# A change to a kernel

A Trainium2 kernel in raw Bass. Each change is traced through the code before it is run; then its result is given, and at the end why.

## The inputs

The reference program's inputs, by name, type and shape:

~~~text
L0_attn_a_hidden_states: float32 [2, 1024, 256]
L0_attn_a_Wq: float32 [256, 256]
L0_attn_a_bq: float32 [256]
L0_attn_a_Wk: float32 [256, 256]
L0_attn_a_bk: float32 [256]
L0_attn_a_Wv: float32 [256, 256]
L0_attn_a_bv: float32 [256]
L0_attn_a_Wo: float32 [256, 256]
L0_attn_a_bo: float32 [256]
L0_attn_b_wq: float32 [256, 256]
L0_attn_b_wk: float32 [256, 64]
L0_attn_b_wv: float32 [256, 64]
L0_attn_b_wo: float32 [256, 256]
L0_ffn_w_gate: float32 [256, 1024]
L0_ffn_w_up: float32 [256, 1024]
L0_ffn_w_down: float32 [1024, 256]
~~~

## The kernel

This version passes the check below. Parts that the changes do not touch are left out, as marked.

~~~python
from contextlib import ExitStack
import concourse.bass as bass
from concourse import mybir
F32 = mybir.dt.float32
BF16 = mybir.dt.bfloat16
ALU = mybir.AluOpType
ACT = mybir.ActivationFunctionType
AX = mybir.AxisListType
P = 128
BATCH, SEQ, D = 2, 1024, 256
TOKENS = BATCH * SEQ
TILES = TOKENS // P
BT = SEQ // P
DK = D // P
HEADS, HD = 32, 8
KV_HEADS = 8
WINDOW = 128
MASK = -10000000000.0
SCALE = 1.0 / float(HD) ** 0.5
EPS = 1e-5
INNER = 1024
BANK = 512
HALF = SEQ // BANK
GH = 4
GPB = HEADS // GH
GROUPS = BATCH * GPB
PARTS = 3
BLOCKS = 6
RUNS = ((0, 3), (3, 2), (5, 1))
ROWS = HD * BLOCKS
MROW = ROWS + 8
PAR = 64
UNITS = HALF * BT
CHUNKS = GH * BT
CPH = CHUNKS // HALF
LAG = 2
PRING = 4
BAND_AT = 7 * P
AREA = 23552
TWO_ONES = (1.0019378662109375, -1.0058441162109375)
VW = 32
def masked_blocks(unit):
    qh, kt = divmod(unit, BT)
    return [(kind, kt + kind - qh * (BANK // P)) for kind in (0, 1)
            if kt + kind < BT and (kt + kind) // (BANK // P) == qh]
def chunk_of(c):
    qh, r = divmod(c, CPH)
    head, qt = divmod(r, BT // HALF)
    return qh, head, qt
SLOTS = GH * UNITS + HALF
S_BANKS = (0, 1, 7)
def slot_of(u, head, ahead=True):
    return 1 + GH * u + head + (u > LAG) + (u > BT + LAG and ahead)
def turn_slot(g, qh):
    if qh:
        return GH * (LAG + 1) + 1
    return 0 if isinstance(g, int) and g == 0 else GH * (BT + LAG + 1) + 2 - SLOTS
MASKED_UNITS = [u for u in range(UNITS) if masked_blocks(u)]
MPG = len(MASKED_UNITS)
def hybrid_kernel(nc, x_in, wq_a, bq_a, wk_a, bk_a, wv_a, bv_a, wo_a, bo_a,
                  wq_b, wk_b, wv_b, wo_b, w_gate, w_up, w_down, out):
    ctx = ExitStack()
    with ctx:
        def sb(name, shape, dt=F32):
            return ctx.enter_context(nc.sbuf_tensor(name, shape, dt))
        def sem(name):
            return ctx.enter_context(nc.semaphore(name))
        def dram(name, shape, dt):
            return nc.dram_tensor(name, shape, dt, kind="Internal").ap()
# ... lines 70 to 107 left out
        def carve(at, shape, dt):
            n = 1
            for size in shape:
                n *= size
            end = at + n * (4 if dt == F32 else 2) // 4
            assert end <= AREA, end
            v = area[:, at:end]
            if dt != F32:
                v = v.bitcast(dt)
            names = "abcd"[:len(shape)]
            return v.rearrange("p (" + " ".join(names) + ") -> p " + " ".join(names),
                               **dict(zip(names, shape))), end
# ... lines 120 to 131 left out
        q_max_end = at
        hid, at = carve(0, [2, INNER // P, BANK], F32)
        gated, at = carve(at, [2, BANK], F32)
        mag, at = carve(at, [4, BANK], F32)
        wins, at = carve(at, [6, BANK], BF16)
# ... lines 137 to 147 left out
        psum = ctx.enter_context(nc.psum_tensor("psum", [P, 8, BANK], F32))
        PV_BANK = 6
# ... lines 150 to 164 left out
        area_set = sem("area_set")
# ... lines 166 to 178 left out
        x_biased, x_attended, x_fed = sem("x_biased"), sem("x_attended"), sem("x_fed")
        gate_ready, up_ready, silu_done, hid_done, mag_done, wins_done, tally_done, tally2_done, sparse_done, down_ready = (
            sem(s) for s in ("gate_ready", "up_ready", "silu_done", "hid_done", "mag_done", "wins_done",
                             "tally_done", "tally2_done", "sparse_done", "down_ready"))
        QUARTERS = [
            [(0, 0, P), (1, 0, P), (0, 1, P), (1, 1, P)],
            [(0, 0, P), (1, 0, KV_HEADS * HD), (0, 1, P)],
        ]
        PCH = [2 * len(q) for q in QUARTERS]
        PBASE = [0, BATCH * PCH[0]]
        VCH = [BT // 2, 1]
        VBASE = [0, BATCH * VCH[0]]
        O_BANKS = [(2, 3), (4, 5), (6, 7), (6, 7)]
        SD = 16 * len(RUNS)
        NQ = [len(q) for q in QUARTERS]
        QBASE = [0, BATCH * NQ[0]]
        w_a = [[wqkvo[0], wqkvo[1], wqkvo[2], wqkvo[3]], [wqo_b[0], wkv_b[0], wkv_b[1], wqo_b[1]]]
        STACK_DMAS = 64
        SLOT = [0, 1, 2, 3, 0, 1, 2, 3] + [0, 1, 0, 2, 3, 1]
        def stored(slot, pairs):
            return SD * SLOT[:pairs].count(slot)
        def loads(G, buf):
            return STACK_DMAS // 2 * (G - buf) + STACK_DMAS
        block = ctx.enter_context(nc.Block())
        @block.sync
        def _(sp):
# ... lines 205 to 220 left out
            def store_stacks(a, b):
                for j, (w, m, rows) in enumerate(QUARTERS[a]):
# ... lines 223 to 225 left out
                    for q_part, (blk, many) in enumerate(RUNS):
                        if w == 0:
                            src = parts[SLOT[n]][0:rows, q_part:q_part + 1, :].to_broadcast((rows, many, SEQ))
                        else:
                            src = parts[SLOT[n]][0:rows, 0:many, :]
                        to = slice(blk, blk + many)
                        if a == 1 and w == 1:
                            dst = k_stacks_b[b * GPB:(b + 1) * GPB, :, to, :].rearrange("g d k t -> (g d) k t")
                        else:
                            stacks = ((q_stacks, k_stacks), (q_stacks_b, None))[a][w]
                            dst = stacks[g0:g0 + P // HD // GH, :, :, to, :].rearrange("g h d k t -> (g h d) k t")
                        sp.dma_start(dst, src).then_inc(stacks_stored[SLOT[n]], 16)
                    if b == 0 and j == 1:
                        for i in (SLOT[n - 1], SLOT[n]):
                            sp.wait_ge(stacks_stored[i], stored(i, n + 1))
# ... lines 241 to 243 left out
            def load_max_rows(a, g, buf):
                for row_half in range(2):
# ... lines 246 to 250 left out
                    if a == 0:
                        sp.dma_start(k_max[lo:lo + ROWS, buf, :, :],
                                     k_stacks[g, :, :, :, keys].rearrange(
                                         "a d k t -> (d k) a t")).then_inc(max_loaded[buf], 16)
                    else:
                        sp.dma_start(k_max[lo:lo + ROWS, buf, 0, :],
                                     k_stacks_b[g, :, :, keys].rearrange("d k t -> (d k) t")
                                     ).then_inc(max_loaded[buf], 16)
            def load_st_rows(a, g, buf):
                for par in range(2):
                    lo = PAR * par
                    qs = (q_stacks, q_stacks_b)[a]
                    sp.dma_start(q_st[lo:lo + ROWS, buf, :, :],
                                 qs[g, par::2].rearrange("a d k t -> (d k) a t")).then_inc(st_loaded[buf], 16)
                    if a == 0:
                        sp.dma_start(k_st[lo:lo + ROWS, buf, :, :],
                                     k_stacks[g, par::2].rearrange("a d k t -> (d k) a t")).then_inc(st_loaded[buf], 16)
                    else:
                        sp.dma_start(k_st[lo:lo + ROWS, buf, 0, :],
                                     k_stacks_b[g].rearrange("d k t -> (d k) t")).then_inc(st_loaded[buf], 16)
            def load_max_stack(a, g, buf):
                if not isinstance(g, int) or g >= 2 or a:
                    sp.wait_ge(max_ready, CHUNKS * (GROUPS * a + g - 1))
                load_max_rows(a, g, buf)
            def load_st_stack(a, g, buf):
                if not isinstance(g, int) or g >= 2 or a:
                    sp.wait_ge(st_ready, GH * UNITS * (GROUPS * a + g - 1))
                load_st_rows(a, g, buf)
# ... lines 279 to 291 left out
            def store_ctx(a, g, qh):
                sp.wait_ge(ctx_copied, HALF * (GROUPS * a + g) + qh + 1)
                sp.dma_start(ctx_rows[a][g, :, :, qh * BANK:(qh + 1) * BANK], ctx_sb[:, qh, :]).then_inc(ctx_stored, 16)
            def group(a, g, buf, first=False, ahead=2):
                if ahead >= 1:
                    load_st_stack(a, g + 1, 1 - buf)
                if ahead >= 2:
                    load_max_stack(a, g + 2, buf)
                if not first:
                    store_ctx(a, g - 1, 1)
                move_max(a, g, buf, 1)
                store_ctx(a, g, 0)
                if ahead >= 1:
                    move_max(a, g + 1, 1 - buf, 0)
            def store_inverses(a, b):
                sp.dma_start(sums[:, b, :],
                             ctx_rows[a][b * GPB:(b + 1) * GPB, :, HD, :].rearrange(
                                 "g i (s c) -> g i s c", c=2 * P)).then_inc(sums_loaded, 16)
                sp.wait_ge(isums_ready, BATCH * a + b + 1)
                sp.dma_start(inv_rows[a][b].rearrange("h (s c) -> h s c", c=2 * P),
                             isums[:, b, :]).then_inc(inv_stored, 16)
                sp.wait_ge(inv_stored, 16 * (BATCH * a + b + 1))
# ... lines 314 to 361 left out
        def _(pe):
            def norm_transpose(k, b):
                n = 2 * k + b
                for tp in range(BT // 2):
                    pe.wait_ge(ln_xn, BT * n + 2 * tp + 2)
                    if 4 * n + tp >= 2:
                        pe.wait_ge(ln_evac, 4 * n + tp - 1)
                    for t in range(2):
                        for d in range(DK):
                            mm = pe.transpose(psum[:, 6 + tp % 2, (t * DK + d) * P:(t * DK + d + 1) * P],
                                              xn[:, 2 * tp + t, d * P:(d + 1) * P], ident[:])
                    mm.then_inc(ln_tr, 1)
            def project(a, b):
                pe.wait_ge(w_loaded[a], 64)
                pe.wait_ge(ln_evac, 4 * (4 * a + b) + 4)
                if a == 1:
                    pe.wait_ge(hid_done, 28 + 4 * b)
                for j, (w, m, rows) in enumerate(QUARTERS[a]):
                    for half in range(HALF):
                        n = PBASE[a] + b * PCH[a] + 2 * j + half
                        if n >= 4:
                            pe.wait_ge(rest_done, n - 3)
                        for k in range(DK):
                            mm = pe.matmul(psum[0:rows, n % 4, :], w_a[a][w][:, k, m * P:m * P + rows],
                                           xnT[:, k, b * SEQ + half * BANK:b * SEQ + (half + 1) * BANK],
                                           start=(k == 0), stop=(k == DK - 1))
                        mm.then_inc(proj_ready, 1)
                if a == 1:
                    pe.wait_ge(x_fed, 6 + 2 * b)
                width = (D, KV_HEADS * HD)[a]
                per = BANK // width
                for v in range(VCH[a]):
                    n = VBASE[a] + b * VCH[a] + v
                    if n >= 2:
                        pe.wait_ge(v_done, n - 1)
                    for t in range(per):
                        tok = b * SEQ + (v * per + t) * P
                        for k in range(DK):
                            mm = pe.matmul(psum[:, 4 + n % 2, t * width:(t + 1) * width], xnT[:, k, tok:tok + P],
                                           w_a[a][2][:, k, :], start=(k == 0), stop=(k == DK - 1))
                    mm.then_inc(v_ready, 1)
            def max_scores(a, g, buf, c):
# ... lines 404 to 409 left out
                for half in (1, 0):
                    lo = PAR * half
                    mm = pe.matmul(psum[:, 2 + 2 * (c % 2) + half, :],
                                   q_max[lo:lo + PAR, buf, head, tile * P:(tile + 1) * P],
                                   k_max[lo:lo + PAR, buf, 0 if a else head, :], start=True, stop=True)
                mm.then_inc(max_ready, 1)
            def turn_max(a, g, qh):
                n = HALF * (GROUPS * a + g) + qh
                pe.wait_ge(mparts_ready, n + 1)
                slot = SLOTS * (GROUPS * a + g) + turn_slot(g, qh)
                if slot >= len(S_BANKS):
                    pe.wait_ge(slot_used, slot - len(S_BANKS) + 1)
                bank = psum[:, S_BANKS[slot % len(S_BANKS)], :].bitcast(BF16)
                pe.transpose(bank[0:CPH * PARTS, 0:P], mparts[:, qh].rearrange("p a c i -> p (a c i)"),
                             ident_bf[:]).then_inc(mT_ready, 1)
            def scores(a, g, buf, u, head, ahead):
                qh, kt = divmod(u, BT)
                slot = SLOTS * (GROUPS * a + g) + slot_of(u, head, ahead)
                if head == 0 and u == 0:
                    pe.wait_ge(st_loaded[buf], loads(GROUPS * a + g, buf))
                if head == 0 and kt == 0:
                    pe.wait_ge(mrow_loaded, 32 * (HALF * (GROUPS * a + g) + qh + 1))
                if slot >= len(S_BANKS):
                    pe.wait_ge(slot_used, slot - len(S_BANKS) + 1)
                lo = PAR * (head % 2)
                pe.matmul(psum[:, S_BANKS[slot % len(S_BANKS)], :],
                          k_st[lo:lo + PAR, buf, 0 if a else head // 2, kt * P:(kt + 1) * P],
                          q_st[lo:lo + PAR, buf, head // 2, qh * BANK:(qh + 1) * BANK],
                          start=True, stop=True).then_inc(st_ready, 1)
            def times_v(a, g, buf, u, part, ahead):
                qh, kt = divmod(u, BT)
                if part == 0:
                    if a == 1 and u in MASKED_UNITS:
                        pe.wait_ge(masked, MPG * g + MASKED_UNITS.index(u) + 1)
                    else:
                        pe.wait_ge(slot_used, SLOTS * (GROUPS * a + g) + slot_of(u, GH - 1, ahead) + 1)
                    if u == 0:
                        pe.wait_ge(vaug_ready, GROUPS * a + g + 1)
                    if kt == 0 and HALF * (GROUPS * a + g) + qh:
                        pe.wait_ge(ctx_copied, HALF * (GROUPS * a + g) + qh)
                cols = slice(part * BANK // 2, (part + 1) * BANK // 2)
                for head in range(GH):
                    mm = pe.matmul(psum[head * VW:(head + 1) * VW, PV_BANK, cols], vaug[:, buf, kt, head, :],
                                   probs[:, u % PRING, head, cols], start=(kt == 0 and part == 0),
                                   stop=(kt == BT - 1), skip_group_check=True)
                if part == 1:
                    mm.then_inc(pv_done, 1)
            def group(a, g, buf, first=False, ahead=True):
                for u in range(UNITS):
                    if u == LAG + 1:
                        turn_max(a, g, 1)
                    if u == BT + LAG + 1 and ahead:
                        turn_max(a, g + 1, 0)
                    if not ahead and u >= UNITS - BT:
                        project_tile(a, u - (UNITS - BT))
                    v = (u - LAG) % UNITS
                    of = (a, g, buf, v) if u >= LAG else (a, g - 1, 1 - buf, v)
                    for step in range(2):
                        scores(a, g, buf, u, 2 * step, ahead)
                        if ahead:
                            max_scores(a, g + 1, 1 - buf, 2 * u + step)
                        if u < LAG and first:
                            scores(a, g, buf, u, 2 * step + 1, ahead)
                        elif v % BT:
                            scores(a, g, buf, u, 2 * step + 1, ahead)
                            times_v(*of, step, ahead or u < LAG)
                        else:
                            if step:
                                times_v(*of, 0, ahead or u < LAG)
                                times_v(*of, 1, ahead or u < LAG)
                            scores(a, g, buf, u, 2 * step + 1, ahead)
            def project_tile(a, tile):
                c, t = divmod(tile, 4)
                pair = t // 2
                if t == 0:
                    pe.wait_ge(ctxn_ready, 4 * a + c + 1)
                if c == 3 and t % 2 == 0:
                    pe.wait_ge(x_attended, 8 * a + 4 + pair + 1)
                for m in range(DK):
                    mm = pe.matmul(psum[:, O_BANKS[c][pair], t % 2 * D:(t % 2 + 1) * D],
                                   ctxn[:, c % 2, m, t * P:(t + 1) * P], w_a[a][3][:, m, :],
                                   start=(m == 0), stop=(m == DK - 1))
                if t % 2:
                    mm.then_inc(o_ready, 1)
            def project_out(a, c):
                for t in range(4):
                    project_tile(a, 4 * c + t)
            def gate_up(f, c, h):
                pe.wait_ge(ln_evac, 4 * (2 * (2 * f + 1) + c // HALF) + 4)
                if f == 0 and c == 3 and h == 1:
                    pe.wait_ge(rest_done, PBASE[1] + PCH[1])
                for r in range(4):
                    n = 32 * f + 8 * c + 4 * h + r
                    cols = slice(h * 4 * P + r, (h + 1) * 4 * P, 4)
                    for w, base, done in ((wg, 0, gate_ready), (wu, 2, up_ready)):
                        if n >= 2:
                            pe.wait_ge(hid_done, n - 1)
                        for k in range(DK):
                            mm = pe.matmul(psum[:, base + r % 2, :], w[:, k, cols],
                                           xnT[:, k, c * BANK:(c + 1) * BANK], start=(k == 0), stop=(k == DK - 1))
                        mm.then_inc(done, 1)
            def down(f, c, first=0, last=INNER // P - 1):
                half = INNER // P // 2
                pe.wait_ge(sparse_done, 8 * f + 2 * c + last // half + 1)
                if f == 0 and c == 3 and first == 0:
                    pe.wait_ge(v_done, VBASE[1] + VCH[1])
                for pair in range(2):
                    if c and first == 0:
                        pe.wait_ge(x_fed, 8 * f + 2 * (c - 1) + pair + 1)
                    for t in range(2):
                        tok = (2 * pair + t) * P
                        to = psum[:, 4 + 2 * pair + t, 0:D] if c == 3 else psum[:, 4 + pair, t * D:(t + 1) * D]
                        for i in range(first, last + 1):
                            mm = pe.matmul(to, hid[:, c % 2, i, tok:tok + P], wd[:, i, :],
                                           start=(i == 0), stop=(i == INNER // P - 1))
                    if last == INNER // P - 1:
                        mm.then_inc(down_ready, 1)
            def attend(a):
                pe.wait_ge(rest_done, PBASE[a] + BATCH * PCH[a])
                pe.wait_ge(v_done, VBASE[a] + BATCH * VCH[a])
                for c in range(CHUNKS):
                    if c == CPH + 3:
                        turn_max(a, 0, 0)
                    max_scores(a, 0, 0, c)
                group(a, 0, 0, first=True)
                for i in range(0, (GROUPS - 2) // 2):
                    group(a, 2 * i + 1, 1)
                    group(a, 2 * i + 2, 0)
                group(a, GROUPS - 1, 1, ahead=False)
                for u in range(UNITS - LAG, UNITS):
                    for part in range(2):
                        times_v(a, GROUPS - 1, 1, u, part, False)
            pe.wait_ge(const_ready, 1)
            for b in range(BATCH):
                norm_transpose(0, b)
            for b in range(BATCH):
                project(0, b)
            for a in range(2):
                attend(a)
                pe.wait_ge(ctx_copied, HALF * GROUPS * (a + 1))
                norm_transpose(2 * a + 1, 0)
                if a == 0:
                    pe.wait_ge(wf_loaded, 48)
                gate_up(a, 0, 0)
                gate_up(a, 0, 1)
                project_out(a, 2)
                gate_up(a, 1, 0)
                project_out(a, 3)
                down(a, 0)
                gate_up(a, 1, 1)
                norm_transpose(2 * a + 1, 1)
                gate_up(a, 2, 0)
                down(a, 1)
                gate_up(a, 2, 1)
                gate_up(a, 3, 0)
                down(a, 2)
                if a == 0:
                    norm_transpose(2, 0)
                    project(1, 0)
                gate_up(a, 3, 1)
                down(a, 3, last=INNER // P // 2 - 1)
                down(a, 3, first=INNER // P // 2)
                if a == 0:
                    norm_transpose(2, 1)
                    project(1, 1)
        @block.scalar
        def _(act):
            def norm(k, b):
                n = 2 * k + b
                act.wait_ge(ln_mv, n + 1)
                if n == 0:
                    act.wait_ge(const_ready, 1)
                act.activation(std[:], mv[:, :, 1], ACT.Sqrt, bias=eps[:]).then_inc(ln_sd, 1)
            def copy_transposed(k, b):
                n = 2 * k + b
                for tp in range(BT // 2):
                    act.wait_ge(ln_tr, 4 * n + tp + 1)
                    act.copy(xnT[:, :, (b * BT + 2 * tp) * P:(b * BT + 2 * tp + 2) * P].rearrange(
                        "p d (t c) -> p d t c", t=2),
                        psum[:, 6 + tp % 2, :].rearrange("p (t d c) -> p d t c", t=2, d=DK)).then_inc(ln_evac, 1)
            def split(a, b):
                for i in range(PCH[a] + 1):
                    if i < PCH[a]:
                        j, half = divmod(i, HALF)
                        w, m, rows = QUARTERS[a][j]
                        n, s = PBASE[a] + b * PCH[a] + i, QBASE[a] + b * NQ[a] + j
                        if SLOT[s] in SLOT[:s] and half == 0:
                            act.wait_ge(stacks_stored[SLOT[s]], stored(SLOT[s], s))
                        act.wait_ge(proj_ready, n + 1)
                        dst = parts[SLOT[s]][0:rows, 0, half * BANK:(half + 1) * BANK]
                        if a == 0:
                            act.activation(dst, psum[0:rows, n % 4, :], ACT.Identity,
                                           bias=bqk[:, w, m:m + 1]).then_inc(hi_done, 1)
                        else:
                            act.copy(dst, psum[0:rows, n % 4, :]).then_inc(hi_done, 1)
                    if i:
                        j, half = divmod(i - 1, HALF)
                        w, m, rows = QUARTERS[a][j]
                        n, s = PBASE[a] + b * PCH[a] + i - 1, QBASE[a] + b * NQ[a] + j
                        act.wait_ge(rest_done, n + 1)
                        act.copy(parts[SLOT[s]][0:rows, 1, half * BANK:(half + 1) * BANK],
                                 resid[0:rows, n % 2, :]).then_inc(mid_done, 1)
            def exps(a, g, u, ahead):
                G = GROUPS * a + g
                if not isinstance(g, int) or UNITS * G + u >= PRING:
                    act.wait_ge(pv_done, UNITS * G + u - PRING + 1)
                for head in range(GH):
                    act.wait_ge(st_ready, GH * (UNITS * G + u) + head + 1)
                    act.activation(probs[:, u % PRING, head, :],
                                   psum[:, S_BANKS[slot_of(u, head, ahead) % len(S_BANKS)], :], ACT.Exp,
                                   scale=SCALE).then_inc(slot_used, 1)
            def copy_turned(a, g, qh):
                n = HALF * (GROUPS * a + g) + qh
                act.wait_ge(mT_ready, n + 1)
                if not isinstance(g, int) or n >= 2:
                    act.wait_ge(mrow_stored, 16 * (n - 1))
                bank = psum[:, S_BANKS[turn_slot(g, qh) % len(S_BANKS)], :].bitcast(BF16)
                act.copy(mT[:, qh, :], bank[0:CPH * PARTS, 0:P]).then_inc(slot_used, 1)
            def copy_ctx(a, g, qh):
                n = HALF * (GROUPS * a + g) + qh
                act.wait_ge(pv_done, UNITS * (GROUPS * a + g) + (qh + 1) * BT)
                if not isinstance(g, int) or n >= 2:
                    act.wait_ge(ctx_stored, 16 * (n - 1))
                act.copy(ctx_sb[:, qh, :], psum[:, PV_BANK, :]).then_inc(ctx_copied, 1)
            def group(a, g, first=False, ahead=True):
                for u in range(UNITS):
                    if u == LAG and not first:
                        copy_ctx(a, g - 1, 1)
                    if u == BT + LAG:
                        copy_ctx(a, g, 0)
                    if u == LAG + 1:
                        copy_turned(a, g, 1)
                    if u == BT + LAG + 1 and ahead:
                        copy_turned(a, g + 1, 0)
                    exps(a, g, u, ahead)
            def silu_and_size(f, c, h):
                if c == 0 and h == 0:
                    act.wait_ge(ctx_stored, 16 * HALF * GROUPS * (f + 1))
                for r in range(5):
                    n = 32 * f + 8 * c + 4 * h + r
                    if r < 4:
                        act.wait_ge(gate_ready, n + 1)
                        if n >= 2:
                            act.wait_ge(hid_done, n - 1)
                        act.activation(gated[:, r % 2, :], psum[:, r % 2, :], ACT.Silu).then_inc(silu_done, 1)
                    if r:
                        act.wait_ge(hid_done, n)
                        if r == 1 and 8 * f + 2 * c + h:
                            act.wait_ge(wins_done, 3 * (8 * f + 2 * c + h))
                        act.activation(mag[:, r - 1, :], hid[:, c % 2, 4 * h + r - 1, :],
                                       ACT.Abs).then_inc(mag_done, 1)
            def attend(a):
                for i in range(4):
                    act.wait_ge(stacks_stored[i], stored(i, QBASE[a] + BATCH * NQ[a]))
                copy_turned(a, 0, 0)
                group(a, 0, first=True)
                with act.Fori(0, (GROUPS - 2) // 2) as i:
                    group(a, 2 * i + 1)
                    group(a, 2 * i + 2)
                group(a, GROUPS - 1, ahead=False)
                copy_ctx(a, GROUPS - 1, 1)
# ... lines 671 to 699 left out
        def _(dve):
            def norm(k, b):
                n = 2 * k + b
                if k == 0:
                    dve.wait_ge(x_loaded[b], 16)
                elif k % 2:
                    dve.wait_ge(x_attended, 8 * (k // 2) + 4 * (b + 1))
                else:
                    dve.wait_ge(x_fed, 4 * (b + 1))
                if n:
                    dve.wait_ge(ln_xn, BT * n)
                for t in range(BT):
                    ins = dve.bn_stats(stats[:, t, :], x[:, b * BT + t, :])
                ins.then_inc(ln_stats, 1)
                dve.wait_ge(ln_stats, n + 1)
                for t in range(BT):
                    ins = dve.bn_aggr(mv[:, t, :], stats[:, t, :])
                ins.then_inc(ln_mv, 1)
                dve.wait_ge(ln_sd, n + 1)
                dve.reciprocal(rstd[:], std[:]).then_inc(ln_rstd, 1)
                dve.wait_ge(ln_rstd, n + 1)
                for t in range(BT):
                    if n and t % 2 == 0:
                        dve.wait_ge(ln_tr, 4 * (n - 1) + t // 2 + 1)
                    dve.tensor_scalar(xn[:, t, :], x[:, b * BT + t, :], mv[:, t, 0:1], rstd[:, t:t + 1],
                                      ALU.subtract, ALU.mult).then_inc(ln_xn, 1)
            def copy_v(a, b):
                for v in range(VCH[a]):
                    n = VBASE[a] + b * VCH[a] + v
                    dve.wait_ge(v_ready, n + 1)
                    bank = psum[:, 4 + n % 2, :]
                    if a == 0:
                        dve.tensor_tensor(
                            vsb[:, b * GPB:(b + 1) * GPB, 2 * v:2 * v + 2, :].rearrange("p g k c -> p k g c"),
                            bank.rearrange("p (k g c) -> p k g c", k=2, g=GPB),
                            bv_rows[:].rearrange("p (o g c) -> p o g c", o=1, g=GPB).to_broadcast((P, 2, GPB, GH * HD)),
                            ALU.add).then_inc(v_done, 1)
                    else:
                        dve.tensor_copy(
                            vsb[:, b * GPB:(b + 1) * GPB, :, 0:HD].rearrange("p g k c -> p k g c"),
                            bank.rearrange("p (k g c) -> p k g c", k=BT, g=GPB)).then_inc(v_done, 1)
            def split(a, b):
                for i in range(PCH[a] + 1):
                    if i < PCH[a]:
                        j, half = divmod(i, HALF)
                        w, m, rows = QUARTERS[a][j]
                        n, s = PBASE[a] + b * PCH[a] + i, QBASE[a] + b * NQ[a] + j
                        dve.wait_ge(hi_done, n + 1)
                        hi = parts[SLOT[s]][0:rows, 0, half * BANK:(half + 1) * BANK]
                        if n >= 2:
                            dve.wait_ge(lo_done, n - 1)
                        if a == 0:
                            dve.scalar_tensor_tensor(out=resid[0:rows, n % 2, :], in0=psum[0:rows, n % 4, :],
                                                     scalar=bqk[:, w, m:m + 1], in1=hi, op0=ALU.add,
                                                     op1=ALU.subtract).then_inc(rest_done, 1)
                        else:
                            dve.tensor_tensor(resid[0:rows, n % 2, :], psum[0:rows, n % 4, :], hi,
                                              ALU.subtract).then_inc(rest_done, 1)
                    if i:
                        j, half = divmod(i - 1, HALF)
                        w, m, rows = QUARTERS[a][j]
                        n, s = PBASE[a] + b * PCH[a] + i - 1, QBASE[a] + b * NQ[a] + j
                        dve.wait_ge(mid_done, n + 1)
                        dve.tensor_tensor(parts[SLOT[s]][0:rows, 2, half * BANK:(half + 1) * BANK],
                                          resid[0:rows, n % 2, :],
                                          parts[SLOT[s]][0:rows, 1, half * BANK:(half + 1) * BANK],
                                          ALU.subtract).then_inc(lo_done, 1)
                copy_v(a, b)
            def maxima(a, g, c):
                qh, head, qt = chunk_of(c)
                r = c % CPH
                G = GROUPS * a + g
                col = (head % 2) * (CPH // 2) + (head // 2) * (BT // HALF) + qt
                if r == 0 and (not isinstance(g, int) or G >= 1):
                    dve.wait_ge(mparts_ready, HALF * (G - 1) + qh + 1)
                dve.wait_ge(max_ready, CHUNKS * G + c + 1)
                slot = psum[:, 2 + 2 * (c % 2):4 + 2 * (c % 2), :].rearrange("p b c -> p (b c)")
                if a == 0:
                    dve.tensor_reduce(mneg[:, qh, col:col + 1], slot, AX.X, ALU.max, negate=True).then_inc(max_used, 1)
                else:
                    if not isinstance(g, int) or c >= 2 or g:
                        dve.wait_ge(max_used, CHUNKS * G + c - 1)
                    dve.sem_inc(max_started, 1)
                    at = BAND_AT - P * (qh * (BT // HALF) + qt)
                    dve.tensor_tensor_reduce(band_out[:, c % 2, :], slot, band[:, at:at + SEQ], 1.0, -3.0e38,
                                             ALU.add, ALU.max, mneg[:, qh, col:col + 1]).then_inc(max_used, 1)
            def group(a, g):
                for c in range(CHUNKS):
                    maxima(a, g + 1, c)
            def invert_sums(a, b):
                dve.wait_ge(sums_loaded, 16 * (BATCH * a + b + 1))
                dve.reciprocal(isums[:, b, :], sums[:, b, :]).then_inc(isums_ready, 1)
            def divide_ctx(a, c):
                dve.wait_ge(ctx_loaded[c % 2], 64 * (2 * a + c // 2 + 1))
                dve.tensor_tensor(ctxn[:, c % 2], ctxn[:, c % 2], inv[:, c % 2], ALU.mult).then_inc(ctxn_ready, 1)
            def add_attention(a, c):
                for pair in range(2):
                    n = 2 * c + pair
                    dve.wait_ge(o_ready, 8 * a + n + 1)
                    xs = x[:, 2 * n:2 * n + 2, :].rearrange("p t d -> p (t d)")
                    dve.tensor_tensor(xs, psum[:, O_BANKS[c][pair], :], xs, ALU.add).then_inc(x_attended, 1)
            def hidden(f, c, h):
                n0 = 8 * f + 2 * c + h
                if c >= 2 and h == 0:
                    dve.wait_ge(down_ready, 8 * f + 2 * (c - 1))
                for r in range(4):
                    n = 4 * n0 + r
                    dve.wait_ge(up_ready, n + 1)
                    dve.wait_ge(silu_done, n + 1)
                    dve.tensor_tensor(hid[:, c % 2, 4 * h + r, :], psum[:, 2 + r % 2, :], gated[:, r % 2, :],
                                      ALU.mult).then_inc(hid_done, 1)
                dve.wait_ge(mag_done, 4 * (n0 + 1))
                if n0:
                    dve.wait_ge(tally2_done, 4 * n0)
                for lo, w0, w1 in ((0, 0, 3), (1, 3, 5), (2, 5, 6)):
                    k = w1 - w0
                    dve.tensor_tensor(wins[:, w0:w1, :], mag[:, lo:lo + 1, :].to_broadcast((P, k, BANK)),
                                      mag[:, lo + 1:4, :], ALU.is_ge).then_inc(wins_done, 1)
                dve.wait_ge(wins_done, 3 * (n0 + 1))
                if n0:
                    dve.wait_ge(sparse_done, n0)
                for r, (i, j, op) in enumerate(((0, 1, ALU.add), (3, 4, ALU.add), (5, 1, ALU.subtract),
                                                (2, 4, ALU.add))):
                    dve.tensor_tensor(tally[:, r, :], wins[:, i, :], wins[:, j, :], op).then_inc(tally_done, 1)
                for r, (i, op) in enumerate(((2, ALU.add), (0, ALU.subtract), (3, ALU.subtract), (5, ALU.add))):
                    dve.wait_ge(tally_done, 4 * n0 + r + 1)
                    dve.tensor_tensor(tally2[:, r, :], tally[:, r, :], wins[:, i, :], op).then_inc(tally2_done, 1)
                for r, (need, op) in enumerate(((2.0, ALU.is_ge), (1.0, ALU.is_ge), (0.0, ALU.is_ge),
                                                (1.0, ALU.is_le))):
                    dve.wait_ge(tally2_done, 4 * n0 + r + 1)
                    ins = dve.scalar_tensor_tensor(out=hid[:, c % 2, 4 * h + r, :], in0=tally2[:, r, :], scalar=need,
                                                   in1=hid[:, c % 2, 4 * h + r, :], op0=op, op1=ALU.mult)
                ins.then_inc(sparse_done, 1)
            def add_down(f, c):
                for pair in range(2):
                    dve.wait_ge(down_ready, 8 * f + 2 * c + pair + 1)
                    xs = x[:, 4 * c + 2 * pair:4 * c + 2 * pair + 2, :]
                    if c == 3:
                        down_product = psum[:, 4 + 2 * pair:6 + 2 * pair, 0:D]
                    else:
                        down_product = psum[:, 4 + pair, :].rearrange("p (t d) -> p t d", t=2)
                    dve.tensor_tensor(xs, down_product, xs, ALU.add).then_inc(x_fed, 1)
            def attend(a):
                for c in range(CHUNKS):
                    maxima(a, 0, c)
                group(a, 0)
                with dve.Fori(0, GPB // 2) as i:
                    group(a, 2 * i + 1)
                    group(a, 2 * i + 2)
                invert_sums(a, 0)
                with dve.Fori(GPB // 2, (GROUPS - 2) // 2) as i:
                    group(a, 2 * i + 1)
                    group(a, 2 * i + 2)
                divide_ctx(a, 0)
                divide_ctx(a, 1)
            for b in range(BATCH):
                norm(0, b)
            dve.wait_ge(bias_loaded, 64)
            for b in range(BATCH):
                split(0, b)
            for a in range(2):
                attend(a)
                if a == 0:
                    dve.wait_ge(x_biased, 1)
                add_attention(a, 0)
                add_attention(a, 1)
                norm(2 * a + 1, 0)
                invert_sums(a, 1)
                hidden(a, 0, 0)
                divide_ctx(a, 2)
                divide_ctx(a, 3)
                hidden(a, 0, 1)
                add_attention(a, 2)
                hidden(a, 1, 0)
                add_attention(a, 3)
                norm(2 * a + 1, 1)
                add_down(a, 0)
                hidden(a, 1, 1)
                hidden(a, 2, 0)
                add_down(a, 1)
                hidden(a, 2, 1)
                hidden(a, 3, 0)
                if a == 0:
                    norm(2, 0)
                add_down(a, 2)
                if a == 0:
                    split(1, 0)
                hidden(a, 3, 1)
                add_down(a, 3)
                if a == 0:
                    norm(2, 1)
                    split(1, 1)
        @block.gpsimd
        def _(pool):
            pool.memset(ident[:], 0.0).then_inc(area_set, 1)
            pool.wait_ge(area_set, 1)
            pool.affine_select(out=ident[:], in_=ident[:], compare_op=ALU.not_equal, fill=1.0, base=0,
                               pattern=[[-1, P]], channel_multiplier=1).then_inc(split_done, 1)
            pool.wait_ge(split_done, 1)
            pool.tensor_copy(ident_bf[:], ident[:])
            pool.memset(nought[:], 0.0)
            pool.memset(eps[:], EPS).then_inc(const_ready, 1)
            def extend_v(a, g, buf):
                G = GROUPS * a + g
                if not isinstance(g, int) or g >= 2:
                    pool.wait_ge(pv_done, UNITS * (G - 1))
                if isinstance(g, int) and g == 0:
                    pool.wait_ge(v_done, VBASE[a] + BATCH * VCH[a])
                pool.wait_ge(area_set, 6 + 2 * a)
                src = vsb[:, g, :, 0:(GH * HD, HD)[a]]
                if a == 0:
                    src = src.rearrange("p k (h d) -> p k h d", d=HD)
                else:
                    src = src.rearrange("p k (h d) -> p k h d", h=1).to_broadcast((P, BT, GH, HD))
                pool.tensor_copy(vaug[:, buf, :, :, 0:HD], src).then_inc(vaug_ready, 1)
            def split_max(a, g, qh):
                G = GROUPS * a + g
                n = HALF * G + qh
                pool.wait_ge(max_used, CHUNKS * G + CPH * (qh + 1))
                if not isinstance(g, int) or n >= 2:
                    pool.wait_ge(mT_ready, n - 1)
                def view(t):
                    return t[:, qh, :].rearrange("p (a i) -> p a i", a=2)
                s0 = 1 + 4 * n
                pool.tensor_tensor(mparts[:, qh, :, 0, :], view(mneg), view(nought), ALU.add).then_inc(split_done, 1)
                pool.wait_ge(split_done, s0 + 1)
                pool.tensor_tensor(view(mres1), view(mneg), mparts[:, qh, :, 0, :],
                                   ALU.subtract).then_inc(split_done, 1)
                pool.wait_ge(split_done, s0 + 2)
                pool.tensor_tensor(mparts[:, qh, :, 1, :], view(mres1), view(nought), ALU.add).then_inc(split_done, 1)
                pool.wait_ge(split_done, s0 + 3)
                pool.tensor_tensor(view(mres2), view(mres1), mparts[:, qh, :, 1, :],
                                   ALU.subtract).then_inc(split_done, 1)
                pool.wait_ge(split_done, s0 + 4)
                pool.tensor_tensor(mparts[:, qh, :, 2, :], view(mres2), view(nought), ALU.add).then_inc(mparts_ready, 1)
            def mask_probs(a, g, u, ahead):
                pool.wait_ge(slot_used, SLOTS * (GROUPS * a + g) + slot_of(u, GH - 1, ahead) + 1)
                pool.sem_inc(mask_started, 1)
                for kind, tile in masked_blocks(u):
                    v = probs[:, u % PRING, :, tile * P:(tile + 1) * P]
                    if kind == 0:
                        ins = pool.affine_select(out=v, in_=v, compare_op=ALU.is_ge, fill=0.0, base=0,
                                                 pattern=[[0, GH], [-1, P]], channel_multiplier=1)
                    else:
                        ins = pool.affine_select(out=v, in_=v, compare_op=ALU.is_gt, fill=0.0, base=0,
                                                 pattern=[[0, GH], [1, P]], channel_multiplier=-1)
                ins.then_inc(masked, 1)
            def group(a, g, buf, ahead=True):
                for u in range(UNITS):
                    if u == 0:
                        split_max(a, g, 1)
                    if u == BT and ahead:
                        split_max(a, g + 1, 0)
                    if a == 1 and u in MASKED_UNITS:
                        mask_probs(a, g, u, ahead)
                    if u == 6 and ahead:
                        extend_v(a, g + 1, 1 - buf)
            pool.memset(band[:], MASK).then_inc(area_set, 1)
            pool.wait_ge(area_set, 2)
            pool.affine_select(out=band[:], in_=band[:], compare_op=ALU.is_ge, fill=0.0, base=WINDOW - BAND_AT,
                               pattern=[[1, 15 * P]], channel_multiplier=-1).then_inc(area_set, 1)
            pool.wait_ge(area_set, 3)
            pool.affine_select(out=band[:], in_=band[:], compare_op=ALU.is_gt, fill=0.0, base=BAND_AT,
                               pattern=[[-1, 15 * P]], channel_multiplier=1).then_inc(area_set, 1)
            for a in range(2):
                if a == 1:
                    pool.wait_ge(o_ready, 8)
                pool.memset(area[:, q_max_at:q_max_end], 0.0)
                if a == 1:
                    pool.wait_ge(down_ready, 8)
                pool.memset(area[:, ones_at:vaug_at], TWO_ONES[a]).then_inc(area_set, 1)
                pool.memset(area[:, vaug_at:q_st_at], 1.0)
                if a == 0:
# ... lines 973 to 986 left out
_INS = ["L0_attn_a_hidden_states", "L0_attn_a_Wq", "L0_attn_a_bq", "L0_attn_a_Wk", "L0_attn_a_bk", "L0_attn_a_Wv",
        "L0_attn_a_bv", "L0_attn_a_Wo", "L0_attn_a_bo", "L0_attn_b_wq", "L0_attn_b_wk", "L0_attn_b_wv",
        "L0_attn_b_wo", "L0_ffn_w_gate", "L0_ffn_w_up", "L0_ffn_w_down"]
_OUTS = [((2, 1024, 256), "float32")]
def kernel(**inputs):
# ... lines 992 to 997 left out
    for name in _INS:
        a = _np.ascontiguousarray(inputs[name])
        arrays[f"in_{name}_dram"] = a
        args.append(nc.dram_tensor(f"in_{name}_dram", a.shape, _mybir.dt.from_np(a.dtype), kind="ExternalInput").ap())
    for i, (shape, dtype) in enumerate(_OUTS):
        dt = _mybir.dt.from_np(_np.dtype(dtype))
        args.append(nc.dram_tensor(f"out_{i}_dram", shape, dt, kind="ExternalOutput").ap())
# ... lines 1005 to 1008 left out
~~~

## The check

Each version is built for the chip and then run in the instruction-level simulator with its race detector on. The run must end, and the outputs must be finite and agree with the reference within bounds. A version can fail by a data race, a semaphore race, a deadlock, NaN or inf, wrong values, a read of memory that it has not written, or a refusal by the build. The simulator fills memory that was never written with NaN and refuses most reads of bytes that still belong to an earlier tile.

## Change 1, to the kernel above

~~~diff
--- before.py
+++ after.py
@@ -562,11 +562,14 @@
                 down(a, 1)
                 gate_up(a, 2, 1)
                 gate_up(a, 3, 0)
-                down(a, 2)
-                if a == 0:
+                if a == 1:
+                    gate_up(a, 3, 1)
+                    down(a, 2)
+                else:
+                    down(a, 2)
                     norm_transpose(2, 0)
                     project(1, 0)
-                gate_up(a, 3, 1)
+                    gate_up(a, 3, 1)
                 down(a, 3, last=INNER // P // 2 - 1)
                 down(a, 3, first=INNER // P // 2)
                 if a == 0:
@@ -881,10 +884,12 @@
                 hidden(a, 3, 0)
                 if a == 0:
                     norm(2, 0)
-                add_down(a, 2)
-                if a == 0:
+                    add_down(a, 2)
                     split(1, 0)
-                hidden(a, 3, 1)
+                    hidden(a, 3, 1)
+                else:
+                    hidden(a, 3, 1)
+                    add_down(a, 2)
                 add_down(a, 3)
                 if a == 0:
                     norm(2, 1)
~~~

### Trace

1. The diff, hunk by hunk.
- Hunk 1, TensorE: for `a == 1`, `gate_up(a, 3, 1)` moves ahead of `down(a, 2)`. It touches, among others, banks 0 to 5, `hid`, `xnT`, `gate_ready`, `up_ready`, `hid_done`, `sparse_done`, `x_fed`, `down_ready`.
- Hunk 2, VectorE: for `a == 1`, `hidden(a, 3, 1)` moves ahead of `add_down(a, 2)`. It touches, among others, banks 2 to 5, `hid`, `gated`, `wins`, `x`, `x_fed`, `down_ready`, `sparse_done`.

2. Does `a == 0` change? TensorE runs `down(0, 2)`, `norm_transpose(2, 0)`, `project(1, 0)`, `gate_up(0, 3, 1)`. VectorE runs `norm(2, 0)`, `add_down(0, 2)`, `split(1, 0)`, `hidden(0, 3, 1)`. Both sequences equal the old ones. No instruction, operand, buffer or wait is added or removed.

3. The new tail for `a == 1`.
- TensorE: `gate_up(1,3,0)`, `gate_up(1,3,1)`, `down(1,2)`, `down(1,3,last=3)`, `down(1,3,first=4)`.
- VectorE: `hidden(1,3,0)`, `hidden(1,3,1)`, `add_down(1,2)`, `add_down(1,3)`.
- ScalarE's calls to `silu_and_size` and SyncE's output stores lie in lines left out (671 to 699, 314 to 361).

4. Do the counts keep their meaning? `gate_up` calls keep their order among themselves, as do `down`, `hidden` and `add_down`.
- `gate_ready` and `up_ready`: `gate_up(1,3,1)` has n = 32 + 24 + 4 + r = 60 to 63, giving 61 to 64.
- `down_ready`: 8 after f = 0, since `down(0,3,last=3)` increments nothing. `down(1,2)` gives 13 and 14; `down(1,3,first=4)` gives 15 and 16.
- `sparse_done`: n0 = 14 gives 15; n0 = 15 gives 16.
- `x_fed`: `add_down(1,1)` gives 11 and 12, `add_down(1,2)` 13 and 14, `add_down(1,3)` 15 and 16.
Each semaphore has one incrementing engine and an unchanged sequence, so each wait value is still met by the same increment.

5. Can the moved `gate_up(1,3,1)` start?
- `pe.wait_ge(ln_evac, 4 * (2 * (2 * f + 1) + c // HALF) + 4)` is 4 × 7 + 4 = 32. `gate_up(1,3,0)` already passed the same value.
- The `rest_done` wait needs `f == 0` and is skipped.
- `pe.wait_ge(hid_done, n - 1)` asks 59 and 60 for r = 0, 1. `hidden(1,3,0)` (n = 56 to 59) brings `hid_done` to 60; its own wait `down_ready >= 8 + 2 × 2 = 12` is met by `down(1,1)`, earlier on TensorE.
- r = 2, 3 ask 61 and 62, from `hidden(1,3,1)` r = 0, 1. That call now follows `hidden(1,3,0)` directly. With h = 1 it has no `down_ready` wait. It needs `up_ready` 61, 62 and `silu_done` 61, 62.
- ScalarE, `silu_and_size(1,3,1)`: r = 0 waits `gate_ready >= 61` and `hid_done >= 59`. r = 1 waits `gate_ready >= 62` and `hid_done >= 60`, runs Silu, then waits `hid_done >= 61` and `wins_done >= 45`; 45 = 3 × 15 comes from `hidden(1,3,0)`.
None of these depends on `down(1,2)`. Had VectorE kept `add_down(1,2)` first, it would have waited for `down_ready >= 13` while TensorE waited for `hid_done >= 61`; hunk 2 removes that cycle.

6. Can the rest finish?
- `down(1,2)` waits `sparse_done >= 8 + 4 + 7 // 4 + 1 = 14`, from `hidden(1,2,1)`, and `x_fed >= 11, 12`, from `add_down(1,1)`.
- `add_down(1,2)` waits `down_ready >= 13, 14`.
- `down(1,3,last=3)` waits `sparse_done >= 15` and `x_fed >= 13, 14`.
- `down(1,3,first=4)` waits `sparse_done >= 16`.
- `add_down(1,3)` waits `down_ready >= 15, 16`.
Every producer precedes or is independent of its consumer's engine position. The printed lines hold no cycle.

7. Banks 0 to 3: does `gate_up(1,3,1)` overwrite something unread? At n = 60 it writes banks 0 and 2, last filled at n = 58. `hid_done >= 59` marks the multiply of n = 58, which read `psum[:, 2 + r % 2, :]` after `dve.wait_ge(silu_done, n + 1)`, so bank 0 was read too. At n = 63, banks 1 and 3 wait for 62, the multiply of n = 61. Among the other users of these banks, `add_attention` chunk 0 (banks 2, 3) ran on VectorE before the first `hidden(1, …)`, and `project` does not run after `a == 1`.

8. `hid`: can `down(1,2)` and `hidden(1,3,1)` overlap? They now can. `down(1,2)` reads `hid[:, 0, i, …]` since 2 % 2 = 0; `hidden(1,3,1)` writes `hid[:, 1, 4:8, :]`. `hid` is carved as `[2, 8, 512]` fp32, so words 0 to 4095 against 6144 to 8191: disjoint.
The previous reader of `hid[:, 1, 4:8]` is `down(1,1)`. The old order held `hidden(1,3,1)` behind `down_ready >= 14`; that is gone. What remains: `dve.wait_ge(down_ready, 8 * f + 2 * (c - 1))` = 12 in `hidden(1,3,0)`, ahead on the same engine. Increment 12 sits on the last matmul of `down(1,1)`. The Trainium skill, "TensorE: Matmul & The Clock Gate", states that matmuls start and end in program order, so all its reads are done. Another reader, Abs for (1,1,1), is covered by `mag_done >= 48` in `hidden(1,1,1)`.

9. Banks 4, 5 in `down(1,2)`: pair 0 writes `psum[:, 4, 0:512]` after `x_fed >= 11`, pair 1 writes bank 5 after 12. During this VectorE reads only banks 2, 3 and ScalarE banks 0, 1. The Trainium skill, "PSUM — Partial Sum Buffer", puts a collision at two engines on one bank and quadrant; these banks differ. `add_down(1,2)` reads bank 4 after 13 while TensorE writes bank 5.

10. `down(1,3,last=3)` now directly follows `down(1,2)`. Pair 0 writes banks 4 and 5 after `x_fed >= 13`, which covers only the read of bank 4. Is bank 5 still unread? `add_down(1,2)` pair 1 reads bank 5 after `down_ready >= 14` and increments `x_fed` to 14. For c = 3, `to = psum[:, 4 + 2 * pair + t, 0:D]`: pair 0, t = 1 is bank 5. The wait before it is `8 + 2 × 2 + 0 + 1 = 13`; the wait for 14 comes only at pair 1. So another line must order this write.

11. What ordered it before? `gate_up(1,3,1)` stood between, waiting `hid_done >= 61`, incremented by `hidden(1,3,1)`, which followed both pairs of `add_down(1,2)` on VectorE. In the new order every `hid_done` and `sparse_done` increment precedes `add_down(1,2)`. Between `down(1,2)` and the bank 5 write TensorE waits only on `sparse_done >= 15` and `x_fed >= 13`; the `v_done` wait needs `f == 0`. Nothing ties the write to the read that yields 14. After increment 13, VectorE starts reading 512 columns of bank 5 while TensorE issues four matmuls into bank 4, then writes `psum[:, 5, 0:256]` with `start=True`. These are the bytes of token tile 10's product.

12. Remaining places. Banks 6, 7 are written after `x_fed >= 14`; `ln_evac >= 32` covered their last reader. `add_down(1,3)` and `add_down(1,2)` touch different `x` tiles, 12 to 15 and 8 to 11.

13. Weighing. The build sees the same instructions, and steps 4 to 6 show no cycle or ambiguous wait. Step 11 finds a TensorE write to bank 5 unordered against VectorE's read in `add_down(1,2)` pair 1, a missing edge on every schedule. Wrong values in tile 10 are possible but come later. The forecast is a data race on PSUM bank 5.

Verdict before the run: it fails with a data race (chance of passing: 5 in 100).

### Result

The version failed with a data race.

~~~text
PsumBankConflict: PSUM bank conflict (core 0): DVE READ(psum) and the earlier PE WRITE(psum) both use PSUM bank 5, partitions 0-31, and nothing orders them: the earlier instruction is PE instruction #9056 and engine DVE is only synchronized with PE instructions through #9048.
Prior Instruction I-14456 :  PE Matmult out=[dt.float32@psum_set+2560:[[4096, 128], [1, 256]]] in=[dt.float32@wd_set+768:[[2048, 128], [1, 256]], dt.float32@area_set+5760:[[23552, 128], [1, 128]]] start_tensor_calc=False stop_tensor_calc=False tile_size=(128, 128) tile_position=(0, 0) 
Current Instruction I-20131 : DVE TensorTensor wait:S[down_ready]>=14 out=[dt.float32@x_set+2560:[[4096, 128], [1, 512]]] in=[dt.float32@psum_set+2560:[[4096, 128], [1, 512]], dt.float32@x_set+2560:[[4096, 128], [1, 512]]] op=AluOpType.add  update:S[x_fed]++1
~~~

## Trying a fix

Steps 10 and 11 found this: PE #9056 is the i = 3 matmul of pair 0, t = 1 (`psum_set+2560`, bank 5); the DVE read waits `down_ready` 14. The repair must make pair 0 of chunk 3 wait for `x_fed` 14; the `down` wait covers both layers.

~~~diff
--- before.py
+++ after.py
@@ -516,5 +516,5 @@
                 for pair in range(2):
                     if c and first == 0:
-                        pe.wait_ge(x_fed, 8 * f + 2 * (c - 1) + pair + 1)
+                        pe.wait_ge(x_fed, 8 * f + 2 * (c - 1) + (2 if c == 3 else pair + 1))
                     for t in range(2):
                         tok = (2 * pair + t) * P
~~~

For c = 3 the first bank 5 write now follows `x_fed` 14, the increment on the bank 5 read. That read needs `down_ready` 14 from `down(1,2)` and stands behind `hidden(1,3,1)`, which needs `gate_up(1,3,1)`; both `down(1,2)` and `gate_up(1,3,1)` are earlier on TensorE, so no cycle arises. For f = 0 the value is 6, already awaited in `project(1, 0)`. No count moves. The residual risk is a second fault around `hid` or in left-out ScalarE or store lines; steps 5 to 8 make it small. Chance of passing: 93 in 100.

The patched version passed the check.

The pass confirms that waiting for both reads of chunk 2 before chunk 3 starts removes the conflict, with the reordering kept; on a chip it was not run. It orders slightly more than needed: pair 0's matmuls into bank 4 now also wait for the bank 5 read, so that overlap is given up. A wait placed before t = 1 would suffice. Chunks 1 and 2 write one bank per pair and need no mending.

## Why change 1 failed

The Trainium skill, "PSUM — Partial Sum Buffer", asks that PSUM be semaphore-guarded by bank × quadrant. Before the change, `gate_up(a, 3, 1)` supplied that guard indirectly for `a == 1`; for `a == 0` that call and `project(1, 0)` still do. A chip can be harmed too, depending on timing: overlap raises `PSUM_COLLISION`, and an earlier write replaces tile 10's product before it is added.

The trace in hindsight. Steps 10 and 11 decided it.

Step 9's "VectorE reads only banks 2, 3" is false: `add_down(1,2)` pair 0 may read bank 4 while pair 1 of `down(1,2)` writes bank 5, as the step's last sentence states.

Step 11 sketched an overlap; in the simulator's run the write came before the read, but no wait fixed that order. Steps 5 and 13 rested on ScalarE's call order, which is left out; the patched version ran to its end, so that order brought no deadlock.

To carry over. When calls are reordered, list every PSUM bank and quadrant that the newly adjacent matmul group writes, and check that some wait, its own or an earlier one on the same engine, orders each write after the last access there by another engine. A wait in the moved call may have supplied that order indirectly.
